# A change to a kernel

A Trainium2 kernel in raw Bass. Each change is traced through the code before it is run; then its result is given, and at the end why.

## The inputs

From the reference program:

~~~python
kernel_name = 'mk_lm_tower_d1_tok_ids768_r4_114790'
~~~

The reference program's inputs, by name, type and shape:

~~~text
x: int32 [4, 512]
L0_tok_tables: float32 [8, 4096, 24]
L0_tok_ln_scale: float32 [192]
L0_tok_ln_bias: float32 [192]
L0_attn_qkv_w: float32 [576, 192]
L0_attn_qkv_b: float32 [576]
L0_attn_proj_w: float32 [192, 192]
L0_attn_proj_b: float32 [192]
L0_ffn_gate_w: float32 [8, 192]
L0_ffn_w1: float32 [8, 192, 768]
L0_ffn_b1: float32 [8, 768]
L0_ffn_w2: float32 [8, 768, 192]
L0_ffn_b2: float32 [8, 192]
~~~

## The kernel

This version passes the check below. Parts that the changes do not touch are left out, as marked.

~~~python
from contextlib import ExitStack
import concourse.bass as bass
from concourse import mybir
F32 = mybir.dt.float32
BF16 = mybir.dt.bfloat16
I32 = mybir.dt.int32
U32 = mybir.dt.uint32
ALU = mybir.AluOpType
ACT = mybir.ActivationFunctionType
AX_X = mybir.AxisListType.X
P = 128
B, N, C = 4, 512, 192
NH, D = 12, 16
BUCKETS = 4096
CT = N // P
TILES = B * CT
KC, KW = 2, 96
GH = 4
GB = NH // GH
NG = B * GB
GC = GH * D
Q_PARTS, K_PARTS = "HMHMHL", "HHMMLH"
SD = len(Q_PARTS) * D
SLOTS = (4, 2)
UG = 2 * GH
VW = D + 1
E, HID = 8, 768
HC = HID // P
TOPK = 2
NBLK = (B * N * TOPK) // P + E - 1
# ... lines 31 to 37 stand in the diff
def schedule():
    ev = []
    def at(t, rank, kind, *args):
        ev.append((t, rank, kind, args))
    for b in range(B):
        a = GB * UG * b
        first = b == 0
        if first:
# ... lines 46 to 85 stand in the diff
EVENTS = schedule()
PSUM_KINDS = ("x_transpose", "q_proj", "k_proj", "v_proj", "max_unit", "max_row", "exp_unit", "normalise",
              "o_transpose", "proj_norm", "t_transpose", "sim_unit", "proj_out", "gate_transpose", "gate_logits")
UNIT = {ev: k for k, ev in enumerate(e for e in EVENTS if e[0] in PSUM_KINDS)}
SPLIT = {ev: k for k, ev in enumerate(e for e in EVENTS if e[0] in ("q_proj", "k_proj", "t_transpose"))}
def unit(kind, *args):
    return UNIT[(kind, args)]
def build(nc, ids, table, ln_scale, ln_bias, qkv_wt, qkv_b, proj_wt, proj_b, proj_wt_n, proj_b_n, gate_wt, w1, b1, w2, b2, out):
    ctx = ExitStack()
    with ctx:
        def sb(name, shape, dt=F32):
            return ctx.enter_context(nc.sbuf_tensor(name, shape, dt))
# ... lines 98 to 100 left out
        ident = sb("ident", [P, P])
        ids_sb = sb("ids_sb", [P, TILES], I32)
        rows_sb = sb("rows_sb", [P, TILES], I32)
        H = sb("H", [P, TILES, C])
        X = sb("X", [P, CT, C])
        X2 = sb("X2", [P, CT, C])
# ... lines 107 to 122 left out
        P1 = carve(arena1, at1, PRING * 2 * N).rearrange("p (s j n) -> p s j n", s=PRING, j=2)
        XT = carve(arena1, at1, KC * N).rearrange("p (k n) -> p k n", k=KC)
        WQKV = carve(arena1, at1, KC * 3 * C).rearrange("p (k m) -> p k m", k=KC)
        assert at1[0] <= W1B
        PART = KC * N // 2
# ... lines 128 to 135 stand in the diff
        KS = [[sb(f"KS{ps}_{i}", [SD + 2 * (ps == 0), GH, N], BF16)[:, :, :] for i in range(SLOTS[ps])] for ps in range(2)]
        assert at1[0] <= W1B
        w2_free = E * HC * C
        arena2 = sb("arena2", [P, B * CT * NH * VW + PRING * 2 * N + 2 * N])
        w2_sb = arena2[:, 0:w2_free].rearrange("p (e k d) -> p e k d", e=E, k=HC)
        at2 = [0]
        V = [carve(arena2, at2, CT * NH * VW).rearrange("p (c h w) -> p c h w", c=CT, h=NH) for _ in range(B)]
        P2 = carve(arena2, at2, PRING * 2 * N).rearrange("p (s j n) -> p s j n", s=PRING, j=2)
        ACCS = carve(arena2, at2, 2 * N).rearrange("p (s n) -> p s n", s=2)
# ... lines 145 to 151 stand in the diff
        MX = sb("MX", [P, 2, 4 * GH])
        MRH = sb("MRH", [4 * GH, 2, P], BF16)
        MRM = sb("MRM", [4 * GH, 2, P], BF16)
        rec = sb("rec", [P, CT, GH])
        x_flat, x_at = X[:, :, :].rearrange("p c d -> p (c d)"), [0]
        zeros = sb("zeros", [P, C])
        ones = sb("ones", [P, P])
        before = sb("before", [P, P])
# ... lines 160 to 178 left out
        OHR = 8
# ... lines 180 to 189 left out
        W1S = [carve(arena3, at3, KC * HID).rearrange("p (k h) -> p k h", k=KC) for _ in range(2)]
        HT = [carve(arena3, at3, HID).rearrange("p (k t) -> p k t", k=HC) for _ in range(2)]
        b2_b = carve(arena3, at3, E * C).rearrange("p (e d) -> p e d", e=E)
        XG = [T[:, i, :] for i in range(2)]
        XGT = [OT[:, :, i * P:(i + 1) * P] for i in range(2)]
        Y = [T[:, 2 + i, :] for i in range(2)]
# ... lines 196 to 206 stand in the diff
        ids_in, lnw_in, wqkv_in, pw_in, gt_in = (sem(s) for s in ("ids_in", "lnw_in", "wqkv_in", "pw_in", "gt_in"))
        ident_set, consts_set, ones_set, rows_ready = (sem(x) for x in ("ident_set", "consts_set", "ones_set", "rows_ready"))
        gathered = [sem(f"gathered{b}") for b in range(B)]
        filled = [sem(f"psum_filled{s}") for s in range(RING)]
        freed = [sem(f"psum_freed{s}") for s in range(RING)]
        hi_written, mid_written, lo_written, row_hi = (sem(x) for x in ("hi_written", "mid_written", "lo_written", "row_hi"))
# ... lines 213 to 215 left out
        qk_loaded = {x: [sem(f"{x}_loaded{s}") for s in range(SLOTS[0])] for x in "qk"}
        row_loaded = [sem(f"row_loaded{s}") for s in range(SLOTS[0])]
        sim_loaded = {x: [sem(f"sim_{x}_loaded{s}") for s in range(SLOTS[1])] for x in "qk"}
        pv_done = [sem("pv1_done"), sem("pv2_done")]
# ... lines 220 to 222 left out
        sq_done, t_ready, x2_ready = sem("sq_done"), sem("t_ready"), sem("x2_ready")
        x2_stored, h_stored = sem("x2_stored"), sem("h_stored")
# ... lines 225 to 234 left out
        def wait_filled(e, k):
            e.wait_ge(filled[k % RING], k // RING + 1)
        def wait_consumed(e, k):
            e.wait_ge(freed[k % RING], k // RING + 1)
        def part_rows(nm, g):
            return PARTS[nm][GC * (g % 2):GC * (g % 2) + GC, 0, :] if g < 2 else PARTS[nm][GC:2 * GC, 1, :]
        LOADS = 16 * len(Q_PARTS)
        def stack(eng, g, ps, dst, role, parts, done):
            for r, part in enumerate(parts):
# ... lines 244 to 257 stand in the diff
                e.wait_ge(s_, v)
        def over_blocks(eng, step):
            tail = 3
            step(0, 0)
            step(1, 1)
            with eng.Fori(1, (NBLK - tail) // 2) as pair:
# ... lines 264 to 267 left out
        with nc.Block() as block:
            @block.sync
            def _(sp):
                sp.dma_start(ids_sb[:, :].rearrange("p (b c) -> p b c", b=B),
                             ids.rearrange("b (p c) -> p b c", c=CT)).then_inc(ids_in, 16)
                sp.dma_start(scale_b[:, :], ln_scale.partition_broadcast(P)).then_inc(lnw_in, 16)
                sp.dma_start(bias_b[:, :], ln_bias.partition_broadcast(P)).then_inc(lnw_in, 16)
                sp.dma_start(WQKV[0:KW], qkv_wt.rearrange("(k p) m -> p k m", k=KC)).then_inc(wqkv_in, 16)
                sp.dma_start(WQKV[KW:KW + 1, 0, :], qkv_b.unsqueeze(0)).then_inc(wqkv_in, 16)
                sp.dma_start(PW[0:KW], proj_wt.rearrange("(k p) m -> p k m", k=KC)).then_inc(pw_in, 16)
                sp.dma_start(PW[KW:KW + 1, 0, :], proj_b.unsqueeze(0)).then_inc(pw_in, 16)
                sp.dma_start(PWN[0:KW], proj_wt_n.rearrange("(k p) m -> p k m", k=KC)).then_inc(pw_in, 16)
                sp.dma_start(PWN[KW:KW + 1, 0, :], proj_b_n.unsqueeze(0)).then_inc(pw_in, 16)
                sp.dma_start(GT[:, :, :], gate_wt.rearrange("(k p) e -> p k e", k=KC)).then_inc(gt_in, 16)
                for kind, args in EVENTS:
                    if kind == "load_qk":
                        g, = args
                        load_qk(sp, g, QS[0], "Q", Q_PARTS)
                    elif kind == "max_row":
                        g, = args
                        wait_consumed(sp, unit("max_row", g))
                        for r, m in enumerate((MRH, MRM)):
                            sp.dma_start(QS[0][g % SLOTS[0]][SD + r:SD + r + 1, :, :].rearrange("o h n -> o (h n)"),
                                         m[:, g % 2, :]).then_inc(row_loaded[g % SLOTS[0]], 16)
                    elif kind == "load_sim":
# ... lines 293 to 299 stand in the diff
                            sp.wait_ge(zeros_set, 1)
# ... lines 301 to 310 stand in the diff
                        sp.dma_start(x2_rows[rows, :].rearrange("(p c) d -> p c d", c=CT), X2[:, :, :]).then_inc(x2_stored, 16)
                        sp.dma_start(out[rows, :].rearrange("(p c) d -> p c d", c=CT),
                                     H[:, CT * b:CT * (b + 1), :]).then_inc(h_stored, 16)
                sp.wait_ge(lists_ready, 1)
                sp.dma_start(b2_b, b2.partition_broadcast(P)).then_inc(b2_in, 16)
                sp.wait_ge(scattered, 16 * NBLK)
            @block.gpsimd
            def _(pool):
                pool.memset(ident[:, :], 0.0).then_inc(pool_step, 1)
# ... lines 320 to 339 left out
                                   pattern=[[1, P]], channel_multiplier=-1)
                pool.affine_select(out=not_first[:, :, :], in_=not_first[:, :, :], compare_op=ALU.is_gt, fill=0.0, base=0,
                                   pattern=[[0, E], [1, TILES]], channel_multiplier=0).then_inc(iotas_set, 1)
                for kind, args in EVENTS:
# ... lines 344 to 350 stand in the diff
                    elif kind == "load_sim":
                        load_sim(pool, args[0], KS[1], "k", K_PARTS)
                def gather(j):
                    if j >= 2:
# ... lines 355 to 359 left out
                pool.wait_ge(x2_stored, 16 * B)
                for j in range(3):
                    gather(j)
                pool.wait_ge(h_stored, 16 * B)
                pool.wait_ge(dump_in, 16)
                for j in range(NBLK):
# ... lines 366 to 370 left out
                    pool.indirect_dma_start(out, bass.IndirectOffsetOnAxis(ap=slot_dest[:, j:j + 1], axis=0), Y[j % 2], None,
                                            compute_op=ALU.add).then_inc(scattered, 16)
            @block.scalar
            def _(act):
                for kind, args in EVENTS:
                    if kind not in PSUM_KINDS and kind not in ("pv", "mid"):
                        continue
# ... lines 378 to 389 stand in the diff
                        continue
                    k = unit(kind, *args)
# ... lines 392 to 404 stand in the diff
                                      "t_transpose": [sim_loaded["q"], sim_loaded["k"]]}[kind]
# ... lines 406 to 457 stand in the diff
                    act.wait_ge(hid_filled, j + 1)
                    wait_past(act, y_filled, j - 1)
                    act.activation(HT[i].rearrange("p k t -> p (k t)"), hid_ps[i], ACT.Gelu).then_inc(hid_done, 1)
                over_blocks(act, step)
            @block.vector
            def _(dve):
# ... lines 464 to 477 left out
                def norm_stats(mean_var, rstd, src, eps):
                    n = src.shape[1]
                    for c in range(n):
                        last = dve.bn_stats(stats[:, c, :], src[:, c, :])
                    link(last)
                    for c in range(n):
                        last = dve.bn_aggr(mean_var[:, c, :], stats[:, c, :])
                    link(last)
                    rsqrt(rstd, mean_var[:, :, 1], 0.0, eps, n)
                def norm_apply(dst, src, mean_var, rstd):
                    for c in range(src.shape[1]):
                        last = dve.tensor_scalar(dst[:, c, :], src[:, c, :], mean_var[:, c, 0:1], rstd[:, c:c + 1],
                                                 ALU.subtract, ALU.mult)
                    return last
                def layer_norm(dst, src, eps):
                    n = src.shape[1]
                    norm_stats(mv[:, 0:n, :], nt[3][:, 0:n], src, eps)
                    return norm_apply(dst, src, mv, nt[3])
# ... lines 496 to 499 left out
                for kind, args in EVENTS:
                    k = unit(kind, *args) if kind in PSUM_KINDS else None
                    if kind == "embed_norm":
                        b0, b1 = args
                        h = H[:, CT * b0:CT * b1, :]
                        for b in range(b0, b1):
                            dve.wait_ge(gathered[b], 16 * CT)
# ... lines 507 to 511 left out
                    elif kind == "attn_stats":
                        b0, b1 = args
                        tiles = slice(CT * b0, CT * b1)
                        norm_stats(mv_x[:, tiles, :], rstd_x[:, tiles], H[:, tiles, :], 1e-5)
                    elif kind == "attn_norm":
                        b, = args
                        tiles = slice(CT * b, CT * (b + 1))
# ... lines 519 to 525 stand in the diff
                                dve.memset(KS[0][n][SD:SD + 2, :, :], 1.0)
                            dve.memset(acc[0], 0.0)
                            dve.memset(acc[1], 0.0)
                            for n in range(B):
                                last = dve.memset(V[n][:, :, :, D:VW], 1.0)
                            last.then_inc(ones_set, 1)
# ... lines 532 to 596 stand in the diff
                m, r = col["m"][:, :], col["r"][:, :]
                wait_consumed(dve, unit("gate_logits", B - 1))
                dve.wait_ge(iotas_set, 1)
                link(dve.tensor_reduce(m, LG[:, :, :], AX_X, ALU.max))
                dve.tensor_tensor(a, LG[:, :, :], per_expert(m), ALU.subtract).then_inc(shifted, 1)
                dve.wait_ge(exped, 1)
                link(dve.tensor_reduce(m, bb, AX_X, ALU.add))
# ... lines 604 to 650 left out
                rows = row_f[:, :, :].rearrange("p n t -> p (n t)")
# ... lines 652 to 674 left out
                def step(j, i):
# ... lines 676 to 681 left out
                    dve.tensor_tensor(Y[i], y_ps[i], b2_b[:, bass.ds(e, 1), :].rearrange("p o d -> p (o d)"), ALU.add).then_inc(y_biased, 1)
                    dve.wait_ge(y_biased, j + 1)
                    dve.tensor_scalar(Y[i], Y[i], slot_weight[:, bass.ds(j, 1)], None, ALU.mult).then_inc(y_weighted, 1)
                dve.wait_ge(w1_in, 16 * (E + 1))
# ... lines 686 to 688 left out
                dve.wait_ge(b2_in, 16)
                over_blocks(dve, step)
            @block.tensor
            def _(pe):
# ... lines 693 to 716 stand in the diff
                        continue
                    k = unit(kind, *args)
                    s = slot(k)
# ... lines 720 to 726 stand in the diff
                        elif kind == "gate_transpose":
                            pe.wait_ge(x2_ready, b + 1)
                        elif kind == "t_transpose":
                            pe.wait_ge(t_ready, b + 1)
                        else:
# ... lines 732 to 821 stand in the diff
                pe.wait_ge(chosen, 1)
                pe.wait_ge(iotas_set, 1)
                pe.matmul(psum[:, 0, 0:P], before[:, :], chose, start=True, stop=True)
                pe.matmul(psum[:, 1, 0:P], ones[:, :], chose, start=True, stop=True).then_inc(counted, 1)
                pe.wait_ge(tags_ready, 1)
                for q in range(NQ):
                    pe.wait_ge(row_ready, q + 1)
                    last = pe.matmul(psum[:, 2, 0:2 * NBLK], oh_row[:, q % OHR, :], tag[:, q, :, :].rearrange("p s j -> p (s j)"),
                                     start=q == 0, stop=q == NQ - 1)
                    last.then_inc(row_used if q < NQ - 1 else listed, 1)
                def turn(j, i):
                    pe.wait_ge(xg_loaded[i], 8 * (j + 2 - i))
                    wait_past(pe, xgt_ready, j - 1)
                    for kc in range(KC):
                        last = pe.transpose(xgt_ps[i][:, kc, :], XG[i][:, kc * KW:(kc + 1) * KW], ident[:, :])
                    last.then_inc(xgt_filled, 1)
                def first_layer(j, i):
# ... lines 839 to 841 left out
                    for hc in range(HC):
                        for kc in range(KC):
                            rows = KW + (kc == 0)
                            last = pe.matmul(hid_ps[i][:, hc * P:(hc + 1) * P], W1S[i][0:rows, kc, hc * P:(hc + 1) * P],
                                             XGT[i][0:rows, kc, :], start=kc == 0, stop=kc == KC - 1)
                    last.then_inc(hid_filled, 1)
                def second_layer(j, i):
# ... lines 849 to 851 left out
                    for hc in range(HC):
                        last = pe.matmul(y_ps[i], HT[i][:, hc, :], w2_sb[:, bass.ds(e, 1), hc, :].rearrange("p o d -> p (o d)"),
# ... lines 854 to 867 left out
def kernel(x, L0_tok_tables, L0_tok_ln_scale, L0_tok_ln_bias, L0_attn_qkv_w, L0_attn_qkv_b, L0_attn_proj_w,
# ... lines 869 to 888 left out
    args = [nc.dram_tensor(k, a.shape, mybir.dt.from_np(a.dtype), kind="ExternalInput").ap() for k, a in arrays.items()]
# ... lines 890 to 893 left out
~~~

## The check

Each version is built for the chip and then run in the instruction-level simulator with its race detector on. The run must end, and the outputs must be finite and agree with the reference within bounds. A version can fail by a data race, a semaphore race, a deadlock, NaN or inf, wrong values, a read of memory that it has not written, or a refusal by the build. The simulator fills memory that was never written with NaN and refuses most reads of bytes that still belong to an earlier tile.

## Change 1, to the kernel above

~~~diff
--- before.py
+++ after.py
@@ -31,7 +31,7 @@
 DUMP = B * N
 QSCALE = D ** -0.5
 SIM_SCALE = 10.0
-RING = 3
+RING = 6
 PRING = 6
 RSQRT_MAGIC = 0x5F3759DF
 OFF_C, OFF_E = 11, 52
@@ -46,40 +46,47 @@
             at(-9, 0, "embed_norm", 0, 1)
             at(-3, 1, "embed_norm", 1, B)
             at(1, 1, "attn_stats", 1, B)
-        at(-8 if first else a - 17, 0, "attn_norm", b)
-        at(-7 if first else a - 15, 0, "x_transpose", b)
-        at(-6 if first else a - 14, 0, "q_proj", b)
-        at(-5 if first else a - 13, 0, "k_proj", b)
-        at(-5 if first else a - 13, 1, "mid", "q_proj", b)
-        at(-4 if first else a - 12, 0, "v_proj", b)
-        at(-4 if first else a - 12, 1, "mid", "k_proj", b)
+        at(-8 if first else a - 21, 0, "attn_norm", b)
+        for j in range(2):
+            h = j / 2
+            at(-7 + h if first else a - 19 + j, 0, "x_transpose", b, j)
+            at(-6 + h if first else a - 17 + j, 0, "q_proj", b, j)
+            at(-5 + h if first else a - 15 + j, 0, "k_proj", b, j)
+            at(-5 + h if first else a - 16 + j, 1, "mid", "q_proj", b, j)
+            at(-4 + h if first else a - 13 + j, 0, "v_proj", b, j)
+            at(-4 + h if first else a - 14 + j, 1, "mid", "k_proj", b, j)
         d = a + GB * UG - UG + OFF_C + UG + 3
-        at(d + 1, 6, "o_transpose", b, 0)
-        at(d + 2, 6, "proj_norm", b)
+        f = a + GB * UG - UG + OFF_E + UG + 4
+        for j in range(2):
+            h = j / 2
+            at(d + h, 6, "o_transpose", b, 0, j)
+            at(d + 1.5 + h, 6, "proj_norm", b, j)
+            at(d + 5 + h, 6, "t_transpose", b, j)
+            at(d + 6 + h, 6, "mid", "t_transpose", b, j)
+            at(f + h, 6, "o_transpose", b, 1, j)
+            at(f + 2 + h, 6, "proj_out", b, j)
+            at(f + 6 + h, 6, "gate_transpose", b, j)
         at(d + 4, 6, "unit_tokens", b)
-        at(d + 5, 6, "t_transpose", b)
-        at(d + 6, 6, "mid", "t_transpose", b)
-        f = a + GB * UG - UG + OFF_E + UG + 4
-        at(f + 1, 6, "o_transpose", b, 1)
-        at(f + 2, 6, "proj_out", b)
-        at(f + 5, 6, "gate_transpose", b)
-        at(f + 6, 6, "gate_logits", b)
+        at(f + 3, 6, "out_norm", b)
+        at(f + 7, 6, "gate_logits", b)
     for g in range(NG):
         a = UG * g
         at(-3 + g % GB if g < GB else a - 7, 1, "load_qk", g)
         for q in range(UG):
-            at(a + q, 2, "max_unit", g, q)
-            at(a + OFF_C + q, 3, "exp_unit", g, q)
-            at(a + OFF_E + q, 4, "sim_unit", g, q)
+            for j in range(2):
+                at(a + q + j / 2, 2, "max_unit", g, q, j)
+                at(a + OFF_C + q + j / 2, 3, "exp_unit", g, q, j)
+                at(a + OFF_E + q + j / 2, 4, "sim_unit", g, q, j)
             at(a + OFF_E + q + 1, 0, "mask", g, q)
         at(a + UG, 5, "max_row", g)
         for u in range(2):
-            at(a + OFF_C + 5 + 4 * u, 5, "pv", g, u, 0)
-            at(a + OFF_E + 6 + 4 * u, 5, "pv", g, u, 1)
-        at(a + OFF_C + UG + 2, 5, "normalise", g, 0)
-        at(a + OFF_E + UG + 3, 5, "normalise", g, 1)
+            for j in range(2):
+                at(a + OFF_C + 5 + 4 * u + j, 5, "pv", g, u, j, 0)
+                at(a + OFF_E + 6 + 4 * u + j, 5, "pv", g, u, j, 1)
+        at(a + OFF_C + UG + 3, 5, "normalise", g, 0)
+        at(a + OFF_E + UG + 4, 5, "normalise", g, 1)
         b = g // GB
-        ready = GB * UG * b + GB * UG - UG + OFF_C + UG + 3 + 5
+        ready = GB * UG * b + GB * UG - UG + OFF_C + UG + 3 + 6
         at(max(ready + 1, a + OFF_E - 8), 7, "load_sim", g)
     ev.sort(key=lambda e: (e[0], e[1]))
     return [(kind, args) for _, _, kind, args in ev]
@@ -128,8 +135,8 @@
         arena3 = sb("arena3", [P, 9 * PART + 2 * KC * N])
         PARTS = {nm: arena3[:, i * PART:(i + 1) * PART].bitcast(BF16).rearrange("p (k n) -> p k n", k=KC)
                  for i, nm in enumerate(r + part for r in "QKT" for part in "HML")}
-        REST = [arena3[:, 9 * PART + i * KC * N:9 * PART + (i + 1) * KC * N].rearrange("p (k n) -> p k n", k=KC)
-                for i in range(2)]
+        RESTS = 2 * KC
+        REST = [arena3[:, 9 * PART + i * N:9 * PART + (i + 1) * N] for i in range(RESTS)]
         QS = [[carve(arena1, at1, GH * N // 2)[0:SD + 2].bitcast(BF16).rearrange("p (h n) -> p h n", h=GH) if i < 3
                else sb(f"QS0_{i}", [SD + 2, GH, N], BF16)[:, :, :] for i in range(SLOTS[0])],
               [sb(f"QS1_{i}", [SD, GH, N], BF16)[:, :, :] for i in range(SLOTS[1])]]
@@ -145,7 +152,6 @@
         O = [sb(f"O{ps}", [P, CT, C]) for ps in range(2)]
         OT = sb("OT", [KW + 1, KC, N])
         T = sb("T", [P, CT, C])
-        SQ = X2[:, :, :].rearrange("p (j c) d -> p j (c d)", j=2)
         PW = sb("PW", [KW + 1, KC, C])
         PWN = sb("PWN", [KW + 1, KC, C])
         GT = sb("GT", [KW, KC, E])
@@ -196,11 +202,9 @@
         psum = ctx.enter_context(nc.psum_tensor("psum", [P, 8, N], F32))
         acc = [psum[:, 6, :], psum[:, 7, :]]
         def slot(k):
-            return psum[:, 2 * (k % RING):2 * (k % RING) + 2, :]
-        def slot4(k):
-            return slot(k).rearrange("p j (c n) -> p (j c) n", c=2)
-        def slot2(k, c):
-            return slot(k)[:, c // 2, (c % 2) * C:(c % 2 + 1) * C]
+            return psum[:, k % RING, :]
+        def slot_tiles(k):
+            return psum[:, k % RING, 0:2 * C].rearrange("p (c d) -> p c d", c=2)
         hid_ps = [psum[:, 2 * i:2 * i + 2, :].rearrange("p b n -> p (b n)")[:, 0:HID] for i in range(2)]
         xgt_ps = [psum[0:KW, 4 + i, 0:KC * P].rearrange("p (k t) -> p k t", k=KC) for i in range(2)]
         y_ps = [psum[:, 6 + i, 0:C] for i in range(2)]
@@ -244,14 +248,14 @@
                 eng.dma_start(dst[g % SLOTS[ps]][r * D:(r + 1) * D, :, :].rearrange("d h n -> d (h n)"),
                               part_rows(role + part, g % GB)).then_inc(done, 16)
         def load_qk(eng, g, dst, role, parts):
-            eng.wait_ge(lo_written, SPLIT[({"Q": "q_proj", "K": "k_proj"}[role], (g // GB,))] + 1)
+            eng.wait_ge(lo_written, SPLIT[({"Q": "q_proj", "K": "k_proj"}[role], (g // GB, 1))] + 1)
             if g >= SLOTS[0]:
-                wait_filled(eng, unit("exp_unit", g - SLOTS[0], UG - 1))
+                wait_filled(eng, unit("exp_unit", g - SLOTS[0], UG - 1, 1))
             stack(eng, g, 0, dst, role, parts, qk_loaded[role.lower()][g % SLOTS[0]])
         def load_sim(eng, g, dst, side, parts):
-            eng.wait_ge(lo_written, SPLIT[("t_transpose", (g // GB,))] + 1)
+            eng.wait_ge(lo_written, SPLIT[("t_transpose", (g // GB, 1))] + 1)
             if g >= SLOTS[1]:
-                wait_filled(eng, unit("sim_unit", g - SLOTS[1], UG - 1))
+                wait_filled(eng, unit("sim_unit", g - SLOTS[1], UG - 1, 1))
             stack(eng, g, 1, dst, "T", parts, sim_loaded[side][g % SLOTS[1]])
         def wait_past(e, s_, v):
             if not isinstance(v, int) or v > 0:
@@ -293,7 +297,7 @@
                         g, = args
                         load_sim(sp, g, QS[1], "q", Q_PARTS)
                         if g == NG - 1:
-                            sp.wait_ge(pv_done[0], 2 * NG)
+                            sp.wait_ge(pv_done[0], 4 * NG)
                             for e in range(E):
                                 sp.dma_start(w1_sb[0:KW, e], w1[e].rearrange("(k p) h -> p k h", k=KC)).then_inc(w1_in, 16)
                             sp.dma_start(w1_sb[KW:KW + 1, :, 0, :], b1.unsqueeze(0)).then_inc(w1_in, 16)
@@ -301,10 +305,10 @@
                             sp.dma_start(out[DUMP:DUMP + P, :], zeros[:, :]).then_inc(dump_in, 16)
                     elif kind == "normalise" and args == (NG - 1, 1):
                         wait_filled(sp, unit("normalise", NG - 1, 1))
-                        sp.wait_ge(pv_done[0], 2 * NG)
+                        sp.wait_ge(pv_done[0], 4 * NG)
                         for e in range(E):
                             sp.dma_start(w2_sb[:, e], w2[e].rearrange("(k p) d -> p k d", p=P)).then_inc(w2_in, 16)
-                    elif kind == "proj_out":
+                    elif kind == "out_norm":
                         b, = args
                         sp.wait_ge(x2_ready, b + 1)
                         rows = slice(b * N, (b + 1) * N)
@@ -344,7 +348,8 @@
                     if kind == "mid":
                         n = SPLIT[(args[0], args[1:])]
                         pool.wait_ge(mid_written, n + 1)
-                        pool.tensor_tensor(PARTS[args[0][0].upper() + "L"], REST[n % 2], PARTS[args[0][0].upper() + "M"],
+                        part = args[0][0].upper()
+                        pool.tensor_tensor(PARTS[part + "L"][:, args[2], :], REST[n % RESTS], PARTS[part + "M"][:, args[2], :],
                                            ALU.subtract).then_inc(lo_written, 1)
                     elif kind == "load_qk":
                         load_qk(pool, args[0], KS[0], "K", K_PARTS)
@@ -378,12 +383,12 @@
                     if kind == "mid":
                         n = SPLIT[(args[0], args[1:])]
                         wait_consumed(act, unit(*args))
-                        act.activation(PARTS[args[0][0].upper() + "M"], REST[n % 2], ACT.Copy).then_inc(mid_written, 1)
+                        act.activation(PARTS[args[0][0].upper() + "M"][:, args[2], :], REST[n % RESTS], ACT.Copy).then_inc(mid_written, 1)
                         continue
                     if kind == "pv":
-                        g, u, ps = args
-                        if u == 1:
-                            act.wait_ge(pv_done[ps], 2 * g + 2)
+                        g, u, j, ps = args
+                        if (u, j) == (1, 1):
+                            act.wait_ge(pv_done[ps], 4 * g + 4)
                             if g >= 1:
                                 wait_filled(act, unit("normalise", g - 1, ps))
                             act.activation(ACCS[:, ps, :], acc[ps], ACT.Copy).then_inc(acc_saved[ps], 1)
@@ -392,13 +397,13 @@
                     done = freed[k % RING]
                     s = slot(k)
                     if kind == "x_transpose":
-                        b, = args
+                        b, j = args
                         wait_filled(act, k)
                         if b >= 1:
-                            wait_filled(act, unit("v_proj", b - 1))
-                        act.activation(XT[0:KW], s[0:KW], ACT.Copy).then_inc(done, 1)
+                            wait_filled(act, unit("v_proj", b - 1, 1))
+                        act.activation(XT[0:KW, j, :], s[0:KW], ACT.Copy).then_inc(done, 1)
                     elif kind in ("q_proj", "k_proj", "t_transpose"):
-                        b, = args
+                        b, j = args
                         wait_filled(act, k)
                         if b >= 1:
                             loaded = {"q_proj": [qk_loaded["q"]], "k_proj": [qk_loaded["k"]],
@@ -406,52 +411,47 @@
                             for side in loaded:
                                 for g in range(max(0, GB * b - len(side)), GB * b):
                                     act.wait_ge(side[g % len(side)], LOADS * (g // len(side) + 1))
-                        act.activation(PARTS[kind[0].upper() + "H"], s, ACT.Copy).then_inc(hi_written, 1)
+                        act.activation(PARTS[kind[0].upper() + "H"][:, j, :], s, ACT.Copy).then_inc(hi_written, 1)
                     elif kind == "v_proj":
-                        b, = args
+                        b, j = args
                         wait_filled(act, k)
-                        act.activation(V[b][:, :, :, 0:D],
-                                       slot4(k)[:, :, 0:C].rearrange("p c (h d) -> p c h d", d=D), ACT.Copy).then_inc(done, 1)
+                        act.activation(V[b][:, 2 * j:2 * j + 2, :, 0:D],
+                                       slot_tiles(k).rearrange("p c (h d) -> p c h d", d=D), ACT.Copy).then_inc(done, 1)
                     elif kind == "max_row":
                         g, = args
                         wait_filled(act, k)
                         if g >= 2:
                             act.wait_ge(row_loaded[(g - 2) % SLOTS[0]], 32 * ((g - 2) // SLOTS[0] + 1))
-                        act.activation(MRH[:, g % 2, :], s[0:4 * GH, 0, 0:P], ACT.Copy, scale=-1.0).then_inc(row_hi, 1)
+                        act.activation(MRH[:, g % 2, :], s[0:4 * GH, 0:P], ACT.Copy, scale=-1.0).then_inc(row_hi, 1)
                     elif kind in ("exp_unit", "sim_unit"):
-                        g, q = args
+                        g, q, j = args
                         c = UG * g + q
                         ps = int(kind == "sim_unit")
                         wait_filled(act, k)
                         if c >= PRING:
-                            act.wait_ge(pv_done[ps], (c - PRING) // GH + 1)
-                        act.activation((P1, P2)[ps][:, c % PRING, :, :], s, ACT.Exp,
+                            act.wait_ge(pv_done[ps], 2 * ((c - PRING) // GH) + 2)
+                        act.activation((P1, P2)[ps][:, c % PRING, j, :], s, ACT.Exp,
                                        scale=(QSCALE, SIM_SCALE)[ps]).then_inc(done, 1)
-                    elif kind == "o_transpose":
-                        b, ps = args
+                    elif kind in ("o_transpose", "gate_transpose"):
                         wait_filled(act, k)
-                        if (b, ps) != (0, 0):
-                            prev = [unit("proj_norm", b)] if ps else []
-                            prev += [unit("proj_out", b - 1)] if b else []
-                            prev += [unit("proj_norm", b + 1)] if ps and b + 1 < B and unit("proj_norm", b + 1) < k else []
-                            prev = [p for p in prev if p < k]
-                            for p in prev:
-                                wait_filled(act, p)
-                        act.activation(OT[0:KW], s[0:KW], ACT.Copy).then_inc(done, 1)
+                        for reader, j in (("proj_norm", 1), ("proj_out", 1)):
+                            before_k = [unit(reader, n, j) for n in range(B) if unit(reader, n, j) < k]
+                            if before_k:
+                                wait_filled(act, max(before_k))
+                        before_k = [unit("gate_logits", n) for n in range(B) if unit("gate_logits", n) < k]
+                        if before_k:
+                            wait_filled(act, max(before_k))
+                        act.activation(OT[0:KW, args[-1], :], s[0:KW], ACT.Copy).then_inc(done, 1)
                     elif kind == "proj_norm":
                         wait_filled(act, k)
-                        b, = args
+                        b, j = args
                         if b >= 1:
-                            wait_filled(act, unit("t_transpose", b - 1))
+                            wait_filled(act, unit("t_transpose", b - 1, 1))
                         if b >= 2:
                             act.wait_ge(x2_stored, 16 * (b - 1))
-                            wait_filled(act, unit("gate_transpose", b - 2))
-                        flat = slot(k)[:, :, 0:2 * C]
-                        act.activation(SQ, flat, ACT.Square).then_inc(sq_done, 1)
-                        act.activation(T[:, :, :].rearrange("p (j c) d -> p j (c d)", j=2), flat, ACT.Copy).then_inc(done, 1)
-                    elif kind == "gate_transpose":
-                        wait_filled(act, k)
-                        act.activation(OT[0:KW], s[0:KW], ACT.Copy).then_inc(done, 1)
+                            wait_filled(act, unit("gate_transpose", b - 2, 1))
+                        act.activation(X2[:, 2 * j:2 * j + 2, :], slot_tiles(k), ACT.Square).then_inc(sq_done, 1)
+                        act.activation(T[:, 2 * j:2 * j + 2, :], slot_tiles(k), ACT.Copy).then_inc(done, 1)
                 act.wait_ge(shifted, 1)
                 act.activation(rt["b"][:, :, :], rt["a"][:, :, :], ACT.Exp).then_inc(exped, 1)
                 def step(j, i):
@@ -519,7 +519,7 @@
                         if b == 0:
                             norm_stats(mv_x[:, tiles, :], rstd_x[:, tiles], H[:, tiles, :], 1e-5)
                         else:
-                            wait_filled(dve, unit("x_transpose", b - 1))
+                            wait_filled(dve, unit("x_transpose", b - 1, 1))
                         norm_apply(X, H[:, tiles, :], mv_x[:, tiles, :], rstd_x[:, tiles]).then_inc(x_ready, 1)
                         if b == 0:
                             for n in range(SLOTS[0]):
@@ -532,65 +532,70 @@
                     elif kind in ("q_proj", "k_proj", "t_transpose"):
                         n = SPLIT[(kind, args)]
                         dve.wait_ge(hi_written, n + 1)
-                        if n >= 2:
-                            dve.wait_ge(lo_written, n - 1)
-                        dve.tensor_tensor(REST[n % 2], slot(k), PARTS[kind[0].upper() + "H"], ALU.subtract).then_inc(freed[k % RING], 1)
+                        if n >= RESTS:
+                            dve.wait_ge(lo_written, n - RESTS + 1)
+                        dve.tensor_tensor(REST[n % RESTS], slot(k), PARTS[kind[0].upper() + "H"][:, args[1], :], ALU.subtract).then_inc(freed[k % RING], 1)
                     elif kind == "max_unit":
-                        g, q = args
+                        g, q, j = args
                         i, u = q % GH, q // GH
-                        if q == 0 and g >= 2:
+                        if q == 0 and j == 0 and g >= 2:
                             wait_filled(dve, unit("max_row", g - 2))
                         wait_filled(dve, k)
-                        dve.tensor_reduce(MX[:, g % 2, 4 * i + 2 * u:4 * i + 2 * u + 2], slot(k), AX_X, ALU.max
+                        dve.tensor_reduce(MX[:, g % 2, 4 * i + 2 * u + j:4 * i + 2 * u + j + 1], slot(k), AX_X, ALU.max
                                           ).then_inc(freed[k % RING], 1)
                     elif kind == "max_row":
                         g, = args
                         dve.wait_ge(row_hi, g + 1)
-                        dve.scalar_tensor_tensor(MRM[:, g % 2, :], slot(k)[0:4 * GH, 0, 0:P], -1.0,
+                        dve.scalar_tensor_tensor(MRM[:, g % 2, :], slot(k)[0:4 * GH, 0:P], -1.0,
                                                  MRH[:, g % 2, :], ALU.mult, ALU.subtract
                                                  ).then_inc(freed[k % RING], 1)
                     elif kind == "mask":
                         g, q = args
-                        wait_consumed(dve, unit("sim_unit", g, q))
+                        wait_consumed(dve, unit("sim_unit", g, q, 0))
+                        wait_consumed(dve, unit("sim_unit", g, q, 1))
                         p = P2[:, (UG * g + q) % PRING, :, :]
                         dve.scalar_tensor_tensor(p, p, 1.0, p, ALU.is_ge, ALU.mult).then_inc(masked, 1)
                     elif kind == "normalise":
                         g, ps = args
                         wait_filled(dve, k)
-                        v = slot(k)[:, 0, :].rearrange("p (c h w) -> p c h w", c=CT, h=GH)
+                        v = slot(k).rearrange("p (c h w) -> p c h w", c=CT, h=GH)
                         link(dve.reciprocal(rec[:, :, :], v[:, :, :, D]))
                         if g % GB == 0:
                             if g >= GB:
-                                wait_filled(dve, unit("o_transpose", g // GB - 1, ps))
+                                wait_filled(dve, unit("o_transpose", g // GB - 1, ps, 1))
                         o = O[ps][:, :, (g % GB) * GH * D:(g % GB + 1) * GH * D].rearrange("p c (h d) -> p c h d", d=D)
                         dve.tensor_tensor(o, v[:, :, :, 0:D], rec[:, :, :].unsqueeze(3).to_broadcast([P, CT, GH, D]),
                                           ALU.mult).then_inc(freed[k % RING], 1)
                     elif kind == "unit_tokens":
                         b, = args
-                        dve.wait_ge(sq_done, b + 1)
+                        dve.wait_ge(sq_done, 2 * (b + 1))
                         ss = nt[3][:, 0:CT * NH]
                         squares = X2[:, :, :].rearrange("p c (g d h) -> p (c g) d h", g=GB, h=GH)
                         link(dve.tensor_reduce(ss, squares.rearrange("p x d h -> p x h d"), AX_X, ALU.add))
                         rsqrt(ss, ss, 1e-24, 0.0, CT * NH)
-                        wait_consumed(dve, unit("proj_norm", b))
+                        wait_consumed(dve, unit("proj_norm", b, 0))
+                        wait_consumed(dve, unit("proj_norm", b, 1))
                         tiles = T[:, :, :].rearrange("p c (g d h) -> p (c g) d h", g=GB, h=GH)
                         dve.tensor_tensor(tiles, tiles, ss.rearrange("p (x h) -> p x h", h=GH).unsqueeze(2).to_broadcast(
                             [P, CT * GB, D, GH]), ALU.mult).then_inc(t_ready, 1)
                     elif kind == "proj_out":
+                        b, j = args
+                        h = H[:, CT * b + 2 * j:CT * b + 2 * j + 2, :]
+                        wait_filled(dve, k)
+                        dve.tensor_tensor(h, slot_tiles(k), h, ALU.add).then_inc(freed[k % RING], 1)
+                    elif kind == "out_norm":
                         b, = args
-                        h = H[:, CT * b:CT * (b + 1), :]
-                        wait_filled(dve, k)
+                        for j in range(2):
+                            wait_consumed(dve, unit("proj_out", b, j))
                         if b >= 1:
                             dve.wait_ge(x2_stored, 16 * b)
-                            wait_filled(dve, unit("gate_transpose", b - 1))
-                        dve.tensor_tensor(h, slot4(k)[:, :, 0:C], h, ALU.add).then_inc(freed[k % RING], 1)
-                        wait_consumed(dve, k)
-                        layer_norm(X2, h, 1e-5).then_inc(x2_ready, 1)
+                            wait_filled(dve, unit("gate_transpose", b - 1, 1))
+                        layer_norm(X2, H[:, CT * b:CT * (b + 1), :], 1e-5).then_inc(x2_ready, 1)
                     elif kind == "gate_logits":
                         b, = args
                         wait_filled(dve, k)
                         dve.tensor_copy(LG[:, CT * b:CT * (b + 1), :],
-                                        slot(k)[:, 0, 0:CT * E].rearrange("p (c e) -> p c e", e=E)).then_inc(freed[k % RING], 1)
+                                        slot(k)[:, 0:CT * E].rearrange("p (c e) -> p c e", e=E)).then_inc(freed[k % RING], 1)
                 def per_expert(v):
                     return v.unsqueeze(2).to_broadcast([P, TILES, E])
                 a, bb, prob = rt["a"][:, :, :], rt["b"][:, :, :], rt["prob"][:, :, :]
@@ -693,24 +698,23 @@
                 pe.wait_ge(ident_set, 1)
                 for kind, args in EVENTS:
                     if kind == "pv":
-                        if args == (0, 0, 0):
+                        if args == (0, 0, 0, 0):
                             pe.wait_ge(ones_set, 1)
-                        g, u, ps = args
+                        g, u, j, ps = args
                         b = g // GB
                         if ps == 0:
                             for q in range(GH * u, GH * u + GH):
-                                wait_consumed(pe, unit("exp_unit", g, q))
-                            wait_consumed(pe, unit("v_proj", b))
+                                wait_consumed(pe, unit("exp_unit", g, q, j))
+                            wait_consumed(pe, unit("v_proj", b, u))
                         else:
                             pe.wait_ge(masked, UG * g + GH * (u + 1))
-                        if u == 0 and g >= 1:
+                        if u == 0 and j == 0 and g >= 1:
                             pe.wait_ge(acc_saved[ps], g)
-                        for j in range(2):
-                            for i in range(GH):
-                                c = UG * g + GH * u + i
-                                last = pe.matmul(acc[ps][32 * i:32 * i + VW, :], V[b][:, 2 * u + j, GH * (g % GB) + i, :],
-                                                 (P1, P2)[ps][:, c % PRING, j, :], start=(u == 0 and j == 0),
-                                                 stop=(u == 1 and j == 1))
+                        for i in range(GH):
+                            c = UG * g + GH * u + i
+                            last = pe.matmul(acc[ps][32 * i:32 * i + VW, :], V[b][:, 2 * u + j, GH * (g % GB) + i, :],
+                                             (P1, P2)[ps][:, c % PRING, j, :], start=(u == 0 and j == 0),
+                                             stop=(u == 1 and j == 1))
                         last.then_inc(pv_done[ps], 1)
                         continue
                     if kind not in PSUM_KINDS:
@@ -720,7 +724,7 @@
                     if k >= RING:
                         wait_consumed(pe, k - RING)
                     if kind in ("x_transpose", "t_transpose", "o_transpose", "gate_transpose"):
-                        b = args[0]
+                        b, kc = args[0], args[-1]
                         src = O[args[1]] if kind == "o_transpose" else {"x_transpose": X, "t_transpose": T, "gate_transpose": X2}[kind]
                         if kind == "x_transpose":
                             pe.wait_ge(x_ready, b + 1)
@@ -732,90 +736,83 @@
                             for g in range(GB * b, GB * b + GB):
                                 wait_consumed(pe, unit("normalise", g, args[1]))
                         width, stride = (2 * GC, GC) if kind == "t_transpose" else (KW, KW)
+                        for c in range(CT):
+                            last = pe.transpose(s[0:width, c * P:(c + 1) * P], src[:, c, kc * stride:kc * stride + width],
+                                                ident[:, :])
+                    elif kind in ("q_proj", "k_proj"):
+                        b, m = args
+                        m0 = C * (kind == "k_proj") + m * GC
                         for kc in range(KC):
-                            for c in range(CT):
-                                last = pe.transpose(s[0:width, kc, c * P:(c + 1) * P], src[:, c, kc * stride:kc * stride + width],
-                                                    ident[:, :])
-                    elif kind in ("q_proj", "k_proj"):
-                        b, = args
-                        m0 = C * (kind == "k_proj")
-                        wait_consumed(pe, unit("x_transpose", b))
+                            wait_consumed(pe, unit("x_transpose", b, kc))
                         if b == 0:
                             pe.wait_ge(wqkv_in, 32)
                             pe.wait_ge(consts_set, 1)
-                        for m in range(KC):
+                        for kc in range(KC):
+                            rows = KW + (kc == 0)
+                            last = pe.matmul(s, WQKV[0:rows, kc, m0:m0 + 2 * GC], XT[0:rows, kc, :], start=kc == 0, stop=kc == KC - 1)
+                    elif kind == "v_proj":
+                        b, j = args
+                        for kc in range(KC):
+                            wait_consumed(pe, unit("x_transpose", b, kc))
+                        for c in range(2):
                             for kc in range(KC):
                                 rows = KW + (kc == 0)
-                                last = pe.matmul(s[:, m, :], WQKV[0:rows, kc, m0 + m * GC:m0 + m * GC + 2 * GC],
-                                                 XT[0:rows, kc, :], start=kc == 0, stop=kc == KC - 1)
-                    elif kind == "v_proj":
-                        b, = args
-                        wait_consumed(pe, unit("x_transpose", b))
-                        for c in range(CT):
-                            for kc in range(KC):
-                                rows = KW + (kc == 0)
-                                last = pe.matmul(slot4(k)[:, c, 0:C], XT[0:rows, kc, c * P:(c + 1) * P],
+                                last = pe.matmul(slot_tiles(k)[:, c, :], XT[0:rows, kc, (2 * j + c) * P:(2 * j + c + 1) * P],
                                                  WQKV[0:rows, kc, 2 * C:3 * C], start=kc == 0, stop=kc == KC - 1)
                     elif kind == "max_unit":
-                        g, q = args
-                        i, u, sl = q % GH, q // GH, g % SLOTS[0]
-                        if q == 0:
+                        g, q, j = args
+                        i, c, sl = q % GH, 2 * (q // GH) + j, g % SLOTS[0]
+                        if (q, j) == (0, 0):
                             for side in "qk":
                                 pe.wait_ge(qk_loaded[side][sl], LOADS * (g // SLOTS[0] + 1))
-                        for j in range(2):
-                            c = 2 * u + j
-                            last = pe.matmul(s[:, j, :], QS[0][sl][0:SD, i, c * P:(c + 1) * P], KS[0][sl][0:SD, i, :],
-                                             start=True, stop=True)
+                        last = pe.matmul(s, QS[0][sl][0:SD, i, c * P:(c + 1) * P], KS[0][sl][0:SD, i, :], start=True, stop=True)
                     elif kind == "exp_unit":
-                        g, q = args
-                        i, u, sl = q % GH, q // GH, g % SLOTS[0]
-                        if (g, q) == (0, 0):
+                        g, q, j = args
+                        i, c, sl = q % GH, 2 * (q // GH) + j, g % SLOTS[0]
+                        if (g, q, j) == (0, 0, 0):
                             pe.wait_ge(ones_set, 1)
-                        if q == 0:
+                        if (q, j) == (0, 0):
                             pe.wait_ge(row_loaded[sl], 32 * (g // SLOTS[0] + 1))
-                        for j in range(2):
-                            c = 2 * u + j
-                            last = pe.matmul(s[:, j, :], KS[0][sl][:, i, c * P:(c + 1) * P], QS[0][sl][:, i, :],
-                                             start=True, stop=True)
+                        last = pe.matmul(s, KS[0][sl][:, i, c * P:(c + 1) * P], QS[0][sl][:, i, :], start=True, stop=True)
                     elif kind == "sim_unit":
-                        g, q = args
-                        i, u, sl = q % GH, q // GH, g % SLOTS[1]
-                        if q == 0:
+                        g, q, j = args
+                        i, c, sl = q % GH, 2 * (q // GH) + j, g % SLOTS[1]
+                        if (q, j) == (0, 0):
                             for side in "qk":
                                 pe.wait_ge(sim_loaded[side][sl], LOADS * (g // SLOTS[1] + 1))
-                        for j in range(2):
-                            c = 2 * u + j
-                            last = pe.matmul(s[:, j, :], QS[1][sl][:, i, c * P:(c + 1) * P], KS[1][sl][:, i, :], start=True, stop=True)
+                        last = pe.matmul(s, QS[1][sl][:, i, c * P:(c + 1) * P], KS[1][sl][:, i, :], start=True, stop=True)
                     elif kind == "max_row":
                         g, = args
-                        pe.wait_ge(freed[unit("max_unit", g, UG - 1) % RING], unit("max_unit", g, UG - 1) // RING + 1)
-                        wait_consumed(pe, unit("max_unit", g, UG - 2))
-                        last = pe.transpose(s[0:4 * GH, 0, 0:P], MX[:, g % 2, :], ident[:, :])
+                        for q in range(UG - 2, UG):
+                            for j in range(2):
+                                wait_consumed(pe, unit("max_unit", g, q, j))
+                        last = pe.transpose(s[0:4 * GH, 0:P], MX[:, g % 2, :], ident[:, :])
                     elif kind == "normalise":
                         g, ps = args
                         pe.wait_ge(acc_saved[ps], g + 1)
                         for c in range(CT):
-                            last = pe.transpose(s[:, 0, c * P:(c + 1) * P], ACCS[:, ps, c * P:(c + 1) * P], ident[:, :])
+                            last = pe.transpose(s[:, c * P:(c + 1) * P], ACCS[:, ps, c * P:(c + 1) * P], ident[:, :])
                     elif kind in ("proj_norm", "proj_out"):
-                        b, = args
+                        b, j = args
                         norm = kind == "proj_norm"
-                        wait_consumed(pe, unit("o_transpose", b, int(not norm)))
+                        for kc in range(KC):
+                            wait_consumed(pe, unit("o_transpose", b, int(not norm), kc))
                         if b == 0:
                             pe.wait_ge(pw_in, 64)
-                        for c in range(CT):
+                        for c in range(2):
                             for kc in range(KC):
                                 rows = KW + (kc == 0)
-                                last = pe.matmul(slot2(k, c) if norm else slot4(k)[:, c, 0:C], OT[0:rows, kc, c * P:(c + 1) * P],
-                                                 (PWN if norm else PW)[0:rows, kc, :],
-                                                 start=kc == 0, stop=kc == KC - 1)
+                                last = pe.matmul(slot_tiles(k)[:, c, :], OT[0:rows, kc, (2 * j + c) * P:(2 * j + c + 1) * P],
+                                                 (PWN if norm else PW)[0:rows, kc, :], start=kc == 0, stop=kc == KC - 1)
                     elif kind == "gate_logits":
                         b, = args
-                        wait_consumed(pe, unit("gate_transpose", b))
+                        for kc in range(KC):
+                            wait_consumed(pe, unit("gate_transpose", b, kc))
                         if b == 0:
                             pe.wait_ge(gt_in, 16)
                         for c in range(CT):
                             for kc in range(KC):
-                                last = pe.matmul(s[:, 0, c * E:(c + 1) * E], OT[0:KW, kc, c * P:(c + 1) * P], GT[:, kc, :],
+                                last = pe.matmul(s[:, c * E:(c + 1) * E], OT[0:KW, kc, c * P:(c + 1) * P], GT[:, kc, :],
                                                  start=kc == 0, stop=kc == KC - 1)
                     last.then_inc(filled[k % RING], 1)
                 chose = rt["b"][:, :, :].rearrange("p t e -> p (t e)")
~~~

### Trace

1. The diff in order.
- `RING` goes 3 to 6: `filled` and `freed` each have six semaphores, and a slot is now one bank (0–5).
- `schedule`: most kinds gain a half index `j`. `pv` is split into two events per `u`. `out_norm` is new, and offsets shift.
- `REST`: four buffers of `[P, N]` replace two of `[P, KC, N]`. `SQ` is removed.
- `slot` and `slot_tiles` cover one bank.
- `load_qk` and `load_sim` wait on the `(b, 1)` half. `pv_done[0]` target goes 2*NG to 4*NG.
- Pool and ScalarE work per half. The P1/P2 reuse wait becomes `2 * ((c - PRING) // GH) + 2`.
- VectorE: `max_unit`, the REST split and `proj_out` go per half, with `out_norm` separate.
- TensorE: one bank per unit, and `pv` per `j`.

2. Banks. `psum[:, k % RING, :]` uses banks 0–5, and `acc` keeps 6 and 7. `slot_tiles` uses 2*192 = 384 fp32 of 512, inside one bank as the Trainium skill's PSUM page requires. In `v_proj`, c=1 with `start` clears bits of c=0 in that bank, but c=0 has finished its two matmuls by then, so nothing is lost. `q_proj` with m=1 takes columns 64..191, which is 128 rows, and fits. Closed.

3. Do SPLIT, hi, mid and lo keep the same order? For b=0, q is at -6, -5.5, k at -5, -4.5, mid q at -5, -4.5, mid k at -4, -3.5. Both orders are q0 q1 k0 k1. For b=1 (a=24): q 7, 8; k 9, 10; mid q 8, 9; mid k 10, 11. For t_transpose of b=0: d=38, so 43, 43.5 and mids 44, 44.5; no q_proj or k_proj falls between (b=2 has them at 31–34, b=3 at 55–58). REST slot n%4 waits `lo_written >= n - 3`, which covers n-4. Closed.

4. Part reuse. H for block b waits for loads of the earlier groups on `qk_loaded` or `sim_loaded`. Those loads waited for `lo_written` of half 1, which follows all halves in Pool order. M and L then follow H through ScalarE order and `mid_written`. Closed by `act.wait_ge(side[g % len(side)], ...)`.

5. P1 ring. Write c = UG*g + q and pair p = c // 4, which is 2g+u. `exp_unit` c runs at event time c+11 + j/2, rank 3. `pv` ps=0 runs at 4p+16+j, rank 5. A ring of 6 means c = 4p+6 waits `pv_done[0] >= 2p+2`, that is, for `pv` with j=1 at 4p+17. The exp unit itself is at 4p+17 rank 3, ahead of that pv in event order. Does TensorE reach the pv while ScalarE is held? After that exp unit TensorE has at most a sim_unit at the same time before rank 5, fewer than six units, so `wait_consumed(pe, k - RING)` does not look at the held unit. The pv itself needs `exp_unit` (4p..4p+3, j=1), at latest 4p+14.5, already consumed. No cycle here.

6. P2 ring, the same count. `sim_unit` c is at 52+c+j/2, rank 4. `pv` ps=1 is `at(a + OFF_E + 6 + 4 * u + j, 5, ...)`, so 4p+58+j. For c = 6, p = 0: `sim_unit(0, 6, 0)` is at 58 rank 4 and waits `pv_done[1] >= 2*((6-6)//4)+2 = 2`. The first increment is `pv(0,0,0,1)` at 58 rank 5; the second is `pv(0,0,1,1)` at 59 rank 5. Question: how many units does TensorE need to issue between unit k = `sim_unit(0,6,0)` and that second pv?

7. Enumeration after k in TensorE order, with NG = 12 so max and exp streams are both alive:
- 58 rank 5: `pv(0,0,0,1)`, not a unit. It waits `masked >= 4`; mask(0,3) is at 56 and depends on earlier units, so it can issue and `pv_done[1]` becomes 1.
- 58.5: `max_unit(7,2,1)` = k+1; `exp_unit(5,7,1)` (c=47) = k+2; `sim_unit(0,6,1)` = k+3.
- 59 rank 0: `v_proj` of b=3 (a-13 = 59, j=0) = k+4.
- 59 rank 2: `max_unit(7,3,0)` = k+5.
- 59 rank 3: `exp_unit(6,0,0)` = k+6.
- 59 rank 4: `sim_unit(0,7,0)` = k+7.
- 59 rank 5: `pv(0,0,1,1)`.
Other unit kinds at these times: max_row at 8g+8, normalise at 8g+22 and 8g+64, o_transpose at 38 and 62: none lies in the interval. They could only add units.

8. Unit k+6 executes `if k >= RING: wait_consumed(pe, k - RING)`, so TensorE waits for unit k to be freed. Unit k is freed only by ScalarE's `act.activation((P1, P2)[ps]...).then_inc(done, 1)`, which stands behind `act.wait_ge(pv_done[ps], 2 * ((c - PRING) // GH) + 2)`. That needs the pv two entries later on TensorE's own stream. ScalarE holds at `pv_done[1] >= 2` with the value 1; TensorE holds at `freed[k % RING]`. Neither can move.

9. Can another path break the cycle? The waits are issued by each engine's own in-order instruction stream, so a later pv cannot pass the wait of unit k+6. `freed` for k+6's slot counts one increment per unit in that slot; the only missing one is unit k's. No other engine increments `pv_done[1]`. VectorE frees max and split units but not a sim unit. Even without the v_proj, `sim_unit(0,7,0)` would be k+6 and still stand before the pv. Before the change one `pv` at 58 rank 5 held both j and followed unit k at once, so the cycle is new.

10. Remaining places, briefly. `OT` writes wait for the last earlier `proj_norm`, `proj_out` and `gate_logits`, which TensorE fills in order. `mask` waits for both sim halves. `out_norm` waits for both `proj_out` halves before reading H. `pv` waits `v_proj(b, u)`, whose chunks 2u and 2u+1 are the ones it reads. `unit_tokens` waits `sq_done >= 2*(b+1)`, and ScalarE increments it twice per b. No fault shows up ahead of event time 58 in these.

11. Weighing: the P2 ring cycle between TensorE and ScalarE is fixed by the program order of both streams, so it occurs on every schedule, at the first reuse of P2 slot 0. The forecast is a hang near `sim_unit(0, 6, 0)`, with no race found ahead of it.

Verdict before the run: it deadlocks (chance of passing: 3 in 100).

### Result

The version deadlocked.

~~~text
DeadlockException: Deadlock detected!
simulate(): machine quiescent with 8 timeline(s) still parked — deadlock:
  Core 0: ACT waits for SP, SP waits for DVE, DVE waits for ACT.
  The program has branches, so an instruction said to be still to come may never run.
  Core 0: ACT is stuck at I-1169 (Activation, kernel.py:414): q_loaded1 (Sem133) is 96 and must be >= 192. SP I-112 (DMACopy, kernel.py:248) would add 16, but comes 3 instructions after I-108, where SP is stuck; 11 more instructions would add to it.
  Core 0: SP is stuck at I-108 (DMACopy, kernel.py:294): psum_freed1 (Sem120) is 21 and must be >= 23. DVE I-2990 (TensorScalarPtr, kernel.py:549) would add 1, but comes 8 instructions after I-2977, where DVE is stuck; 94 more instructions would add to it.
  Core 0: DVE is stuck at I-2977 (EventSemaphore, just before kernel.py:537): hi_written (Sem125) is 8 and must be >= 9. ACT I-1169 (Activation, kernel.py:414) would add 1, but ACT is stuck at it; 15 more instructions would add to it.
  Core 0: PL is stuck at I-441 (TensorTensor, kernel.py:352): mid_written (Sem126) is 8 and must be >= 9. ACT I-1183 (Activation, kernel.py:386) would add 1, but comes 8 instructions after I-1169, where ACT is stuck; 15 more instructions would add to it.
  Core 0: PE is stuck at I-4994 (EventSemaphore, just before kernel.py:768): psum_freed5 (Sem124) is 20 and must be >= 21. DVE I-2978 (TensorTensor, kernel.py:537) would add 1, but comes 1 instruction after I-2977, where DVE is stuck; 95 more in
~~~

## Trying a fix

ACT at line 414 is `q_proj(2, 0)`. It needs group 5's loads in slot 1, hence `q_loaded1` 192. The change moved that projection from event time 34 to 31, but `load_qk(5)` stayed at 33. SP reaches it only past `max_row(3)` at 32, whose consumer on DVE stands behind the subtraction waiting for `hi_written` 9. PL waits on ACT, PE on DVE; the PE line is cut. The load must precede time a-17 yet follow the last `mid` at a-13 of its own block: group offset -10 does both. Two more slips of moved times: the P2 cycle of steps 6 to 8, cured by moving those `pv` events one earlier; and `o_transpose(b+2, 0, j)` at 86 interleaving in `OT` with `gate_transpose(b, j)`, before `gate_logits` at 87.

~~~diff
--- before.py
+++ after.py
@@ -66,11 +66,11 @@
             at(f + h, 6, "o_transpose", b, 1, j)
             at(f + 2 + h, 6, "proj_out", b, j)
-            at(f + 6 + h, 6, "gate_transpose", b, j)
+            at(f + 5 + h, 6, "gate_transpose", b, j)
         at(d + 4, 6, "unit_tokens", b)
         at(f + 3, 6, "out_norm", b)
-        at(f + 7, 6, "gate_logits", b)
+        at(f + 6, 6, "gate_logits", b)
     for g in range(NG):
         a = UG * g
-        at(-3 + g % GB if g < GB else a - 7, 1, "load_qk", g)
+        at(-3 + g % GB if g < GB else a - 10, 1, "load_qk", g)
         for q in range(UG):
             for j in range(2):
@@ -83,5 +83,5 @@
             for j in range(2):
                 at(a + OFF_C + 5 + 4 * u + j, 5, "pv", g, u, j, 0)
-                at(a + OFF_E + 6 + 4 * u + j, 5, "pv", g, u, j, 1)
+                at(a + OFF_E + 5 + 4 * u + j, 5, "pv", g, u, j, 1)
         at(a + OFF_C + UG + 3, 5, "normalise", g, 0)
         at(a + OFF_E + UG + 4, 5, "normalise", g, 1)
~~~

The load of group 3b-1 now stands at a-18, before `q_proj` at a-17, and after `exp_unit` of its slot's last group at a-21.5. The second P2 `pv` follows the waiting `sim_unit` with no unit between; its masks are one event earlier. `gate_logits` ties with `o_transpose` at 86 but is appended first, so the stable sort keeps it ahead. Left-out reuse of the arenas remains the main risk; the counts otherwise close. Chance of passing: 85 in 100.

The patched version passed the check.

The run passed, though the patched version was not run on a chip. It confirms the load order as a cure and leaves the cycle at `q_proj(2, 0)` gone. The P2 and `OT` hunks were not tested alone, so neither is proven by the run. The patch keeps the halves and six banks and gives up event distance, among others one between masks and `pv` and one between `out_norm` and `gate_transpose`. The tie at 86 still rests on append order. Two sentences of the try need correcting. The load need not precede a-17: it need only stand ahead of what depends, on its own queue, on the write that waits for it, which is the `max_row` at a-16 on SP and the `mid` at a-15 on Pool. And the last mask of a pair stands one event time ahead of its first P2 `pv` and two ahead of its second.

## Why change 1 failed

The deciding rule: where a ScalarE write waits for a load, neither the load's own waits nor anything ahead of it on its queue may depend on that write. Here `max_row(3)` stood ahead of `load_qk(5)` on SP and depended on `q_proj(2, 0)`. Each engine's queue takes its order from `EVENTS`. Before the change the load at 33 stood ahead of `q_proj(2)` at 34, which protected these lines. A chip would hang too, because the waits are unsatisfiable.

Two further rules come from the code, not from a message. A `pv` that frees a P2 slot may stand behind the waiting `sim_unit` by fewer than `RING` units. And `OT` is one buffer, whose ScalarE writes wait only for readers filled earlier: they do not wait for `gate_logits` when it comes later. With `o_transpose(2, 0, 0)` between `gate_transpose(0, 0)` and `gate_logits(0)`, the logits would read the wrong block's values with no hang. Before the change the gate pair stood at 85 and 86, ahead of that transpose at 87.

The trace in hindsight. The forecast was right, but by a wrong cause: the run stopped at event time 31, before the P2 ring.

Step 4 closed the very wait that hangs: "Closed by `act.wait_ge(side[g % len(side)], ...)`". For `q_proj(2,0)` that wait needs a load that came later in the events. Step 10's "No fault shows up ahead of event time 58 in these" covers only the places it lists, and the fault at 31 lies outside them. Its `OT` item, however, weighs only readers that come earlier, and so passes over the overwrite at 86. Step 11's "hang near `sim_unit(0, 6, 0)`" names the wrong place.

The P2 cycle of steps 6 to 9 recounts correctly, but no run reached it unpatched. The patched version lacks it: `pv(0,0,0,1)` moves to 57, and `pv(0,0,1,1)` to 58 rank 5, directly behind `sim_unit(0,6,0)` with no unit between.

To carry over. When a change shifts event times that set the instruction order of several engines, check for every block, and for each load that a write waits for, that neither the load's own waits nor anything ahead of it on the loading queue depends on that write. Then check each shared buffer for a write that now falls between another block's write and its read.
